# A change to a kernel

A Trainium2 kernel in raw Bass. Each change is traced through the code before it is run; then its result is given, and at the end why.

## The inputs

From the reference program:

~~~python
kernel_name = 'mk_metaformer_d1_conv_nchw512_r4_11ce72'
~~~

The reference program's inputs, by name, type and shape:

~~~text
x: float32 [4, 128, 16, 16]
L0_conv_gamma: float32 [128]
L0_conv_beta: float32 [128]
L0_conv_Wqkv: float32 [384, 128]
L0_conv_bqkv: float32 [384]
L0_conv_Wproj: float32 [128, 128]
L0_conv_bproj: float32 [128]
L0_ffn_qidx: int32 [128, 128]
L0_ffn_scales: float32 [1024]
L0_ffn_W: float32 [128, 128]
~~~

## The kernel

This version passes the check below.

~~~python
from contextlib import ExitStack
import concourse.bass as bass
from concourse import mybir
ALU = mybir.AluOpType
ACT = mybir.ActivationFunctionType
AX_X = mybir.AxisListType.X
F32 = mybir.dt.float32
I32 = mybir.dt.int32
NF4 = [-1.0, -0.6961928009986877, -0.5250730514526367, -0.39491748809814453, -0.28444138169288635,
       -0.18477343022823334, -0.09105003625154495, 0.0, 0.07958029955625534, 0.16093020141124725,
       0.24611230194568634, 0.33791524171829224, 0.44070982933044434, 0.5626170039176941,
       0.7229568362236023, 1.0]
NF4_BLOCK = 16
EPS_CHANNEL = 1e-6
EPS_ATTN = 1e-5
EPS_FFN = 1e-5
def metaformer_kernel(nc, x, gamma, beta, wqkv, bqkv, wproj, bproj, qidx, scales, wffn, out):
    B, C, HH, WW = x.shape
    T = HH * WW
    NH = 8
    D = C // NH
    P = 128
    NT = T // P
    GH = 4
    R = P // GH
    NG = NH // GH
    NGRP = B * NG
    NB = B * NH
    NJ = T // R
    NE = 12
    L = B - 1
    assert C == P and NT == 2 and D == 16 and T == 256 and R == 2 * D and B == 4
    MROW = (D, 0)
    x_v = x.rearrange("b c h w -> b c (h w)")
    out_v = out.rearrange("b c h w -> b c (h w)")
    col = lambda v: v.rearrange("(c a) -> c a", a=1)
    with ExitStack() as ctx:
        def sb(name, shape, dt=F32):
            return ctx.enter_context(nc.sbuf_tensor(name, shape, dt))
        def pb(name, shape):
            return ctx.enter_context(nc.psum_tensor(name, shape, F32))
        def sem(name):
            return ctx.enter_context(nc.semaphore(name))
        xs = sb("xs", [P, B, T])
        xb = sb("xb", [P, B, T])
        ident, cmat, avg = sb("ident", [P, P]), sb("cmat", [P, P]), sb("avg", [P, P])
        gcol, bcol, bpcol = sb("gcol", [P, 1]), sb("bcol", [P, 1]), sb("bpcol", [P, 1])
        braw, bsum = sb("braw", [P, 3]), sb("bsum", [P, 3])
        mask, ones = sb("mask", [P, NG]), sb("ones", [P, NG])
        bpv = sb("bpv", [P, 1])
        Q, K, V = range(3)
        bqk = sb("bqk", [P, 2, NG])
        wqkv_n = sb("wqkv_n", [P, 3, C])
        wproj_n, wffn_n = sb("wproj_n", [P, C]), sb("wffn_n", [P, C])
        wqk_t = sb("wqk_t", [P, 2, C])
        wv_t = sb("wv_t", [P, C])
        wx_t = sb("wx_t", [P, 2, C])
        wproj_t, wffn_t = wx_t[:, 0, :], wx_t[:, 1, :]
        qidx_i, qidx_f = sb("qidx_i", [P, C], I32), sb("qidx_f", [P, C])
        scale_s = sb("scale_s", [P, C // NF4_BLOCK])
        pick = sb("pick", [P, len(NF4), C])
        lora_s = sb("lora_s", [P, C // NF4_BLOCK, NF4_BLOCK])
        lora_m, lora_c = sb("lora_m", [P, 2]), sb("lora_c", [P, C])
        w2c_t = sb("w2c_t", [P, C])
        wl_t = sb("wl_t", [P, C])
        eps1, eps2 = sb("eps1", [P, 1]), sb("eps2", [P, 1])
        sq1, ln1v, rs1 = sb("sq1", [P, B, T]), sb("ln1v", [P, B, T]), sb("rs1", [P, B, T])
        tc = sb("tc", [P, B, T])
        qt = sb("qt", [P, B, NG, T])
        kt = sb("kt", [P, B, NG, T])
        vp = sb("vp", [P, B, NT, NH, R])
        mx = sb("mx", [P, NB, NT])
        ex = sb("ex", [P, NE, NT, T])
        ob = sb("ob", [P, B, NG, NJ, R])
        rden = sb("rden", [P, B, NJ, NG])
        on = sb("on", [P, B, NJ, NG, D])
        ot = sb("ot", [P, B, T])
        x1c = sb("x1c", [P, B, T])
        sq2, ln2v, rs2 = sb("sq2", [P, B, T]), sb("ln2v", [P, B, T]), sb("rs2", [P, B, T])
        fr = sb("fr", [P, B, T])
        res = sb("res", [P, B, T])
        S0, S1, S2, E0, E1, OB, MA, MB = (pb(n, [P, 2 * T]) for n in ("S0", "S1", "S2", "E0", "E1", "OB", "MA", "MB"))
        x_in = [sem(f"x_in{b}") for b in range(B)]
        wqkv_in, affine_in, braw_in = sem("wqkv_in"), sem("affine_in"), sem("braw_in")
        wproj_in, wffn_in, nf4_in, bproj_in = sem("wproj_in"), sem("wffn_in"), sem("nf4_in"), sem("bproj_in")
        avg_ok, fill_ok, ident_ok, cmat_ok, eps_ok = (sem(n) for n in ("avg_ok", "fill_ok", "ident_ok", "cmat_ok", "eps_ok"))
        vones_ok, mask_ok, bsum_ok, bqk_ok = (sem(n) for n in ("vones_ok", "mask_ok", "bsum_ok", "bqk_ok"))
        pe_bb, pe_bpv, bpv_ok, xb_ok = (sem(n) for n in ("pe_bb", "pe_bpv", "bpv_ok", "xb_ok"))
        nf4_step, lora_ok = sem("nf4_step"), sem("lora_ok")
        pe_w, wqk_ok, wv_ok, pe_wx, wx_ok = (sem(n) for n in ("pe_w", "wqk_ok", "wv_ok", "pe_wx", "wx_ok"))
        lora_step, pe_w2c, w2c_ok = sem("lora_step"), sem("pe_w2c"), sem("w2c_ok")
        pe_wl, wl_ok = sem("pe_wl"), sem("wl_ok")
        pe_c1, sq1_ok, pe_v1, ln1_ok, rs1_ok, tc_ok = (
            sem(n) for n in ("pe_c1", "sq1_ok", "pe_v1", "ln1_ok", "rs1_ok", "tc_ok"))
        pe_k, pe_q, k_ok, k1_ok, q_ok, pe_v, v_ok = (
            sem(n) for n in ("pe_k", "pe_q", "k_ok", "k1_ok", "q_ok", "pe_v", "v_ok"))
        pe_max, max_ok = sem("pe_max"), sem("max_ok")
        m_in = [sem(f"m_in{g}") for g in range(NGRP)]
        pe_s, ex_ok, pe_av, ob_ok = sem("pe_s"), sem("ex_ok"), sem("pe_av"), sem("ob_ok")
        rden_ok, on_ok, ot_ok = sem("rden_ok"), sem("on_ok"), sem("ot_ok")
        pe_x1, x1_ok, pe_c2, sq2_ok, pe_v2, ln2_ok, rs2_ok = (
            sem(n) for n in ("pe_x1", "x1_ok", "pe_c2", "sq2_ok", "pe_v2", "ln2_ok", "rs2_ok"))
        pe_f, fr_ok, res_ok, stored = (sem(n) for n in ("pe_f", "fr_ok", "res_ok", "stored"))
        (last_ex, last_av, last_ob, last_rden, last_on, last_ot, last_c2, last_sq, last_v2, last_ln, last_rs,
         last_x1, last_x1c, last_f, last_fr, last_res) = (sem("last_" + n) for n in (
             "ex", "av", "ob", "rden", "on", "ot", "c2", "sq", "v2", "ln", "rs", "x1", "x1c", "f", "fr", "res"))
        UNITS = (NB - 2 * GH) // 2
        FIRST_LATE = NB - 2 * GH
        def max_heads(u):
            return (2 * GH + 2 * u, 2 * GH + 2 * u + 1)
        def exp_heads(u):
            g, r = divmod(u, 2)
            return (GH * g + 2, GH * g + 3) if r == 0 else (GH * g, GH * g + 1)
        EXP_ORDER = [v for u in range(UNITS) for v in exp_heads(u)] + list(range(FIRST_LATE, NB))
        EXP_AT = {v: n for n, v in enumerate(EXP_ORDER)}
        def max_bank(v):
            return (S0, S1, S2, OB)[v % GH] if v < 2 * GH else (S0, S1, S2)[(v - 2 * GH) % 3]
        def max_before(v):
            return v - GH if v < 2 * GH + 3 else v - 3
        def exp_bank(n):
            return (E0, E1)[n % 2] if n < FIRST_LATE else (S0, E0, E1, S1, S2, S0, E0, E1)[n - FIRST_LATE]
        CENTER1, VAR1 = (None, None, None, 0), (None, None, None, 1)
        KQ, VAL = (None, None, 1, 3), (None, 3, 5, 9)
        DIVIDE, PROJ = (4, 8), (5, 9)
        CENTER2, VAR2, GATE = (7, 10), (9, 11), (11,)
        W2C, WL = 7, 11
        LATE_G, LATE_B = NGRP - 3, L - 1
        def av_at(u):
            g, r = divmod(u - 2, 2)
            return g if r == 0 and 0 <= g < LATE_G else None
        def due(units, u):
            return units.index(u) if u in units else None
        def front(b):
            return (E0, E1, E0, OB)[b]
        LA, LX, LG = (S1, E0), (OB, S2), (S0, E1)
        def qv_bank(b):
            return OB if b == L else MA
        def x1_bank(b):
            return S1 if b == LATE_B else MB
        block = ctx.enter_context(nc.Block())
        @block.sync
        def _(sp):
            sp.dma_start(xs[:, 0, 0:P], x_v[0][:, 0:P]).then_inc(x_in[0], 16)
            sp.dma_start(wqkv_n[:, :, :], wqkv.rearrange("(a p) c -> p a c", p=P)).then_inc(wqkv_in, 16)
            sp.dma_start(xs[:, 1, :], x_v[1]).then_inc(x_in[1], 16)
            with nc.allow_non_contiguous_dma(reason="small vectors, one element per partition"):
                for part in (Q, K, V):
                    sp.dma_start(braw[:, part:part + 1],
                                 bqkv.rearrange("(h p d a) -> p h d a", h=NH, p=3, a=1)[part]).then_inc(braw_in, 16)
            sp.dma_start(xs[:, 2, :], x_v[2]).then_inc(x_in[2], 16)
            sp.dma_start(wproj_n[:, :], wproj).then_inc(wproj_in, 16)
            sp.dma_start(wffn_n[:, :], wffn).then_inc(wffn_in, 16)
            sp.dma_start(qidx_i[:, :], qidx).then_inc(nf4_in, 16)
            sp.dma_start(scale_s[:, :], scales.rearrange("(o j) -> o j", o=P)).then_inc(nf4_in, 16)
            sp.dma_start(xs[:, 3, :], x_v[3]).then_inc(x_in[3], 16)
            with nc.allow_non_contiguous_dma(reason="the maxima, one element per partition, into rows"):
                for v in range(NB):
                    g, i = divmod(v, GH)
                    b, gi = divmod(g, NG)
                    row = R * i + MROW[gi]
                    sp.wait_ge(max_ok, v + 1)
                    sp.dma_start(qt[row:row + 1, b, gi, :], mx[:, v, :]).then_inc(m_in[g], 16)
            for b in range(L):
                sp.wait_ge(res_ok, b + 1)
                sp.dma_start(out_v[b], res[:, b, :]).then_inc(stored, 16)
            for t in range(NT):
                sp.wait_ge(last_res, t + 1)
                sp.dma_start(out_v[L][:, t * P:(t + 1) * P], res[:, L, t * P:(t + 1) * P]).then_inc(stored, 16)
            sp.wait_ge(stored, 16 * (L + NT))
        @block.gpsimd
        def _(pool):
            pool.wait_ge(fill_ok, 1)
            pool.affine_select(out=cmat[:, :], in_=cmat[:, :], compare_op=ALU.not_equal, fill=1.0 - 1.0 / C, base=0,
                               pattern=[[-1, P]], channel_multiplier=1).then_inc(cmat_ok, 1)
            pool.wait_ge(fill_ok, 2)
            pool.affine_select(out=ident[:, :], in_=ident[:, :], compare_op=ALU.not_equal, fill=1.0, base=0,
                               pattern=[[-1, P]], channel_multiplier=1).then_inc(ident_ok, 1)
            with nc.allow_non_contiguous_dma(reason="small vectors, one element per partition"):
                pool.dma_start(bpcol[:, :], col(bproj)).then_inc(bproj_in, 16)
            pool.memset(vp[:, :, :, :, D:R].rearrange("p b t h r -> p (b t h) r"), 1.0).then_inc(vones_ok, 1)
            pool.wait_ge(nf4_in, 32)
            pool.tensor_copy(qidx_f[:, :], qidx_i[:, :]).then_inc(nf4_step, 1)
            pool.wait_ge(nf4_step, 1)
            for k, value in enumerate(NF4):
                pool.tensor_scalar(pick[:, k, :], qidx_f[:, :], float(k), value, ALU.is_equal, ALU.mult).then_inc(nf4_step, 1)
            pool.wait_ge(bpv_ok, 1)
            for b in range(B):
                pool.wait_ge(x_in[b], 32 if b == 0 else 16)
                pool.tensor_scalar(xb[:, b, :], xs[:, b, :], bpv[:, 0:1], None, ALU.add).then_inc(xb_ok, 1)
            n, half = 1 + len(NF4), len(NF4) // 2
            while half:
                pool.wait_ge(nf4_step, n)
                pool.tensor_tensor(pick[:, 0:half, :], pick[:, 0:half, :], pick[:, half:2 * half, :], ALU.add).then_inc(nf4_step, 1)
                n, half = n + 1, half // 2
            pool.wait_ge(nf4_step, n)
            pool.tensor_tensor(lora_s[:, :, :], pick[:, 0, :].rearrange("o (j k) -> o j k", k=NF4_BLOCK),
                               scale_s[:, :].unsqueeze(2).to_broadcast([P, C // NF4_BLOCK, NF4_BLOCK]),
                               ALU.mult).then_inc(lora_ok, 1)
            for b in range(L):
                pool.wait_ge(fr_ok, b + 1)
                pool.tensor_tensor(res[:, b, :], fr[:, b, :], x1c[:, b, :], ALU.add).then_inc(res_ok, 1)
        @block.scalar
        def _(act):
            act.preload_act_table_set("natural_log_exp_and_others")
            with nc.allow_non_contiguous_dma(reason="small vectors, one element per partition"):
                act.dma_start(xs[:, 0, P:T], x_v[0][:, P:T]).then_inc(x_in[0], 16)
                act.dma_start(bcol[:, :], col(beta)).then_inc(affine_in, 16)
                act.dma_start(gcol[:, :], col(gamma)).then_inc(affine_in, 16)
            act.wait_ge(eps_ok, 2)
            def square1(b):
                act.wait_ge(pe_c1, b + 1)
                act.activation(sq1[:, b, :], front(b)[:, 0:T], ACT.Square).then_inc(sq1_ok, 1)
            def rstd1(b):
                act.wait_ge(pe_v1, b + 1)
                act.activation(ln1v[:, b, :], front(b)[:, T:2 * T], ACT.Ln, bias=eps1[:, 0:1], scale=1.0 + EPS_ATTN).then_inc(ln1_ok, 1)
                act.wait_ge(ln1_ok, b + 1)
                act.activation(rs1[:, b, :], ln1v[:, b, :], ACT.Exp, scale=-0.5).then_inc(rs1_ok, 1)
            def keep_q(b, groups=range(NG)):
                act.wait_ge(pe_q, b + 1)
                for gi in groups:
                    act.activation(qt[:, b, gi, :], qv_bank(b)[:, T:2 * T], ACT.Identity, bias=bqk[:, Q, gi:gi + 1],
                                   scale=mask[:, gi:gi + 1]).then_inc(q_ok, 1)
            def keep_k1(groups):
                act.wait_ge(pe_k, 2)
                for gi in groups:
                    act.activation(kt[:, 1, gi, :], MB[:, 0:T], ACT.Identity, bias=bqk[:, K, gi:gi + 1],
                                   scale=mask[:, gi:gi + 1]).then_inc(k1_ok, 1)
            def keep_v(b):
                act.wait_ge(pe_v, b + 1)
                if b == 0:
                    act.wait_ge(vones_ok, 1)
                act.activation(vp[:, b, :, :, 0:D].rearrange("p t h d -> p (t h) d"),
                               qv_bank(b)[:, 0:T].rearrange("p (x d) -> p x d", d=D), ACT.Copy).then_inc(v_ok, 1)
            def exponential(v):
                n = EXP_AT[v]
                act.wait_ge(pe_s, n + 1)
                if v >= NE:
                    act.wait_ge(pe_av, (v - NE) // GH + 1)
                act.activation(ex[:, v % NE, :, :].rearrange("p t q -> p (t q)"), exp_bank(n)[:, :], ACT.Exp,
                               scale=float(D) ** -0.5).then_inc(ex_ok, 1)
            def exponential_half(v, h):
                n = EXP_AT[v]
                act.wait_ge(pe_s, n + 1)
                act.wait_ge(pe_av, (v - NE) // GH + 1)
                act.activation(ex[:, v % NE, :, h * P:(h + 1) * P],
                               exp_bank(n)[:, :].rearrange("p (t q) -> p t q", t=NT)[:, :, h * P:(h + 1) * P], ACT.Exp,
                               scale=float(D) ** -0.5).then_inc(last_ex, 1)
            def square2(b):
                act.wait_ge(pe_c2, b + 1)
                act.activation(sq2[:, b, :], MA[:, 0:T], ACT.Square).then_inc(sq2_ok, 1)
            def rstd2(b):
                act.wait_ge(pe_v2, b + 1)
                act.activation(ln2v[:, b, :], MA[:, T:2 * T], ACT.Ln, bias=eps2[:, 0:1]).then_inc(ln2_ok, 1)
                act.wait_ge(ln2_ok, b + 1)
                act.activation(rs2[:, b, :], ln2v[:, b, :], ACT.Exp, scale=-0.5).then_inc(rs2_ok, 1)
            square1(0)
            rstd1(0)
            square1(1)
            act.wait_ge(bqk_ok, 2)
            keep_q(0)
            rstd1(1)
            square1(2)
            keep_v(0)
            rstd1(2)
            keep_q(1, (0,))
            keep_k1((0,))
            act.wait_ge(pe_wx, 1)
            act.activation(wx_t[:, :, :].rearrange("c a o -> c (a o)"), E1[:, 0:T], ACT.Copy).then_inc(wx_ok, 1)
            keep_q(1, (1,))
            keep_k1((1,))
            for u in range(UNITS):
                for v in exp_heads(u):
                    exponential(v)
                b = due(VAR2, u)
                if b is not None:
                    rstd2(b)
                b = due(VAL, u)
                if b is not None:
                    keep_v(b)
                if u == 0:
                    act.wait_ge(pe_bpv, 1)
                    act.wait_ge(bproj_in, 16)
                    act.activation(bpv[:, :], MA[:, 0:1], ACT.Identity, bias=bpcol[:, 0:1]).then_inc(bpv_ok, 1)
                b = due(CENTER1, u)
                if b is not None:
                    square1(b)
                b = due(VAR1, u)
                if b is not None:
                    rstd1(b)
                b = due(KQ, u)
                if b is not None:
                    keep_q(b)
                b = due(CENTER2, u)
                if b is not None:
                    square2(b)
            for v in range(FIRST_LATE, FIRST_LATE + GH):
                exponential(v)
            for h in range(NT):
                for v in range(FIRST_LATE + GH, NB):
                    exponential_half(v, h)
            square2(2)
            def last_square(t):
                act.wait_ge(last_c2, t + 1)
                act.activation(sq2[:, L, t * P:(t + 1) * P], LX[t][:, 0:P], ACT.Square).then_inc(last_sq, 1)
            def last_log(t):
                act.wait_ge(last_v2, t + 1)
                act.activation(ln2v[:, L, t * P:(t + 1) * P], LX[t][:, T:T + P], ACT.Ln, bias=eps2[:, 0:1]).then_inc(last_ln, 1)
            def last_rstd(t):
                act.wait_ge(last_ln, t + 1)
                act.activation(rs2[:, L, t * P:(t + 1) * P], ln2v[:, L, t * P:(t + 1) * P], ACT.Exp, scale=-0.5).then_inc(last_rs, 1)
            rstd2(2)
            last_square(0)
            last_square(1)
            last_log(0)
            last_rstd(0)
            last_log(1)
            last_rstd(1)
        @block.vector
        def _(dve):
            dve.memset(avg[:, :], 1.0 / C).then_inc(avg_ok, 1)
            dve.memset(cmat[:, :], -1.0 / C).then_inc(fill_ok, 1)
            dve.memset(ident[:, :], 0.0).then_inc(fill_ok, 1)
            dve.memset(eps1[:, :], EPS_ATTN * EPS_CHANNEL).then_inc(eps_ok, 1)
            dve.memset(eps2[:, :], EPS_FFN).then_inc(eps_ok, 1)
            dve.wait_ge(ident_ok, 1)
            dve.tensor_reduce(mask[:, :], ident[:, :].rearrange("p (i g d) -> p g i d", i=GH, g=NG), mybir.AxisListType.XY,
                              ALU.add).then_inc(mask_ok, 1)
            for gi in range(NG):
                dve.tensor_reduce(ones[:, gi:gi + 1], ident[:, MROW[gi]:P:R], AX_X, ALU.add).then_inc(mask_ok, 1)
            wt = S2[:, 0:3 * C].rearrange("c (h p d) -> c p h d", h=NH, p=3)
            dve.wait_ge(pe_w, 1)
            dve.tensor_copy(wqk_t[:, :, :].rearrange("c a (h d) -> c a h d", d=D), wt[:, Q:K + 1]).then_inc(wqk_ok, 1)
            dve.tensor_copy(wv_t[:, :].rearrange("c (h d) -> c h d", d=D), wt[:, V]).then_inc(wv_ok, 1)
            def scale1(b):
                dve.wait_ge(rs1_ok, b + 1)
                if b == 0:
                    dve.wait_ge(affine_in, 32)
                dve.scalar_tensor_tensor(tc[:, b, :], front(b)[:, 0:T], gcol[:, 0:1], rs1[:, b, :],
                                         ALU.mult, ALU.mult).then_inc(tc_ok, 1)
            def keep_k(b):
                dve.wait_ge(pe_k, b + 1)
                for gi in range(NG):
                    dve.tensor_scalar(kt[:, b, gi, :], MB[:, 0:T], mask[:, gi:gi + 1], bqk[:, K, gi:gi + 1],
                                      ALU.mult, ALU.add).then_inc(k_ok, 1)
            def maximum(v):
                dve.wait_ge(pe_max, v + 1)
                dve.tensor_reduce(mx[:, v, :], max_bank(v)[:, :].rearrange("p (t k) -> p t k", t=NT),
                                  AX_X, ALU.max, negate=True).then_inc(max_ok, 1)
            def turn_o(g):
                b, gi = divmod(g, NG)
                dve.wait_ge(pe_av, g + 1)
                dve.transpose(ob[:, b, gi, :, :].rearrange("p j e -> p (j e)"),
                              OB[:, gi * T:(gi + 1) * T]).then_inc(ob_ok, 1)
            def divide(b):
                dve.wait_ge(ob_ok, NG * (b + 1))
                dve.reciprocal(rden[:, b, :, :], ob[:, b, :, :, D].rearrange("p g j -> p j g")).then_inc(rden_ok, 1)
                dve.wait_ge(rden_ok, b + 1)
                dve.tensor_tensor(on[:, b, :, :, :], ob[:, b, :, :, 0:D].rearrange("p g j d -> p j g d"),
                                  rden[:, b, :, :].unsqueeze(3).to_broadcast([P, NJ, NG, D]), ALU.mult).then_inc(on_ok, 1)
                dve.wait_ge(on_ok, b + 1)
                dve.transpose(ot[:, b, :], on[:, b, :, :, :].rearrange("p j g d -> p (j g d)")).then_inc(ot_ok, 1)
            def keep_x1(b):
                dve.wait_ge(pe_x1, b + 1)
                dve.wait_ge(xb_ok, b + 1)
                dve.tensor_tensor(x1c[:, b, :], x1_bank(b)[:, 0:T], xb[:, b, :], ALU.add).then_inc(x1_ok, 1)
            def scale2(b):
                dve.wait_ge(pe_f, b + 1)
                dve.wait_ge(rs2_ok, b + 1)
                dve.tensor_tensor(fr[:, b, :], MB[:, T:2 * T], rs2[:, b, :], ALU.mult).then_inc(fr_ok, 1)
            dve.wait_ge(pe_bb, 1)
            dve.wait_ge(braw_in, 48)
            dve.tensor_tensor(bsum[:, :], S1[:, 0:3], braw[:, :], ALU.add).then_inc(bsum_ok, 1)
            dve.wait_ge(bsum_ok, 1)
            dve.wait_ge(mask_ok, 3)
            dve.tensor_scalar(bqk[:, Q, :], mask[:, :], bsum[:, Q:Q + 1], None, ALU.mult).then_inc(bqk_ok, 1)
            dve.scalar_tensor_tensor(bqk[:, K, :], mask[:, :], bsum[:, K:K + 1], ones[:, :], ALU.mult, ALU.add).then_inc(bqk_ok, 1)
            scale1(0)
            dve.wait_ge(bqk_ok, 2)
            keep_k(0)
            for v in (0, 1):
                maximum(v)
            scale1(1)
            for v in (2, 3):
                maximum(v)
            scale1(2)
            for v in range(GH, 2 * GH):
                maximum(v)
            for u in range(UNITS):
                for v in max_heads(u):
                    maximum(v)
                b = due(KQ, u)
                if b is not None:
                    keep_k(b)
                b = due(VAR1, u)
                if b is not None:
                    scale1(b)
                g = av_at(u)
                if g is not None:
                    turn_o(g)
                if u == W2C - 1:
                    dve.wait_ge(lora_ok, 1)
                    dve.tensor_reduce(lora_m[:, 0:1], lora_s[:, :, :].rearrange("o j k -> o (j k)"), AX_X,
                                      ALU.add).then_inc(lora_step, 1)
                    dve.wait_ge(lora_step, 1)
                    dve.tensor_scalar(lora_m[:, 1:2], lora_m[:, 0:1], 1.0 / C, None, ALU.mult).then_inc(lora_step, 1)
                    dve.wait_ge(lora_step, 2)
                    dve.tensor_scalar(lora_c[:, :], lora_s[:, :, :].rearrange("o j k -> o (j k)"), lora_m[:, 1:2], None,
                                      ALU.subtract).then_inc(lora_step, 1)
                b = due(DIVIDE, u)
                if b is not None:
                    divide(b)
                b = due(GATE, u)
                if b is not None:
                    scale2(b)
                b = due(PROJ, u)
                if b is not None:
                    keep_x1(b)
                if u == W2C:
                    dve.wait_ge(pe_w2c, 1)
                    dve.tensor_copy(w2c_t[:, :], OB[:, 0:C]).then_inc(w2c_ok, 1)
            dve.wait_ge(pe_wl, 1)
            dve.tensor_copy(wl_t[:, :], OB[:, 0:C]).then_inc(wl_ok, 1)
            turn_o(LATE_G)
            divide(LATE_B)
            scale2(1)
            keep_x1(LATE_B)
            turn_o(LATE_G + 1)
            H = NJ // NT
            for t in range(NT):
                j = slice(t * H, (t + 1) * H)
                dve.wait_ge(last_av, t + 1)
                dve.transpose(ob[:, L, 1, j, :].rearrange("p j e -> p (j e)"),
                              LA[t][:, 0:P]).then_inc(last_ob, 1)
                dve.wait_ge(last_ob, t + 1)
                dve.wait_ge(ob_ok, NGRP - 1)
                dve.reciprocal(rden[:, L, j, :], ob[:, L, :, j, D].rearrange("p g j -> p j g")).then_inc(last_rden, 1)
                dve.wait_ge(last_rden, t + 1)
                dve.tensor_tensor(on[:, L, j, :, :], ob[:, L, :, j, 0:D].rearrange("p g j d -> p j g d"),
                                  rden[:, L, j, :].unsqueeze(3).to_broadcast([P, H, NG, D]), ALU.mult).then_inc(last_on, 1)
                dve.wait_ge(last_on, t + 1)
                dve.transpose(ot[:, L, t * P:(t + 1) * P], on[:, L, j, :, :].rearrange("p j g d -> p (j g d)")).then_inc(last_ot, 1)
            for t in range(NT):
                dve.wait_ge(last_x1, t + 1)
                dve.tensor_tensor(x1c[:, L, t * P:(t + 1) * P], LG[t][:, 0:P], xb[:, L, t * P:(t + 1) * P],
                                  ALU.add).then_inc(last_x1c, 1)
                if t == 0:
                    scale2(2)
            for t in range(NT):
                dve.wait_ge(last_f, t + 1)
                dve.wait_ge(last_rs, t + 1)
                dve.tensor_tensor(fr[:, L, t * P:(t + 1) * P], LG[t][:, T:T + P], rs2[:, L, t * P:(t + 1) * P],
                                  ALU.mult).then_inc(last_fr, 1)
                dve.wait_ge(last_fr, t + 1)
                dve.wait_ge(last_x1c, t + 1)
                dve.tensor_tensor(res[:, L, t * P:(t + 1) * P], fr[:, L, t * P:(t + 1) * P], x1c[:, L, t * P:(t + 1) * P],
                                  ALU.add).then_inc(last_res, 1)
        @block.tensor
        def _(pe):
            free = {}
            def take(bank, sem_, value):
                if bank.name in free:
                    pe.wait_ge(*free[bank.name])
                free[bank.name] = (sem_, value)
            def turn(dst, src):
                return pe.transpose(dst, src, ident[:, :])
            def keep_warm(n):
                for _ in range(n):
                    pe.matmul(S0[:, 0:P], avg[:, :], avg[:, :], start=True, stop=True)
            def center1(b):
                pe.wait_ge(x_in[b], 32 if b == 0 else 16)
                if b == L:
                    pe.wait_ge(max_ok, 2 * GH)
                take(front(b), tc_ok, b + 1)
                pe.matmul(front(b)[:, 0:T], cmat[:, :], xs[:, b, :], start=True, stop=True).then_inc(pe_c1, 1)
            def var1(b):
                pe.wait_ge(sq1_ok, b + 1)
                pe.matmul(front(b)[:, T:2 * T], avg[:, :], sq1[:, b, :], start=True, stop=True).then_inc(pe_v1, 1)
            def project_k(b):
                pe.wait_ge(tc_ok, b + 1)
                if b == 1:
                    take(MB, k1_ok, NG)
                else:
                    take(MB, k_ok, NG * max(b, 1))
                pe.matmul(MB[:, 0:T], wqk_t[:, K, :], tc[:, b, :], start=True, stop=True).then_inc(pe_k, 1)
            def project_q(b):
                pe.wait_ge(tc_ok, b + 1)
                take(qv_bank(b), q_ok, NG * (b + 1))
                pe.matmul(qv_bank(b)[:, T:2 * T], wqk_t[:, Q, :], tc[:, b, :], start=True, stop=True).then_inc(pe_q, 1)
            def values_of(b):
                take(qv_bank(b), v_ok, b + 1)
                for t in range(NT):
                    last = pe.matmul(qv_bank(b)[:, t * C:(t + 1) * C], tc[:, b, t * P:(t + 1) * P],
                                     wv_t[:, :], start=True, stop=True)
                last.then_inc(pe_v, 1)
            def score_max(v, t):
                g, i = divmod(v, GH)
                b, gi = divmod(g, NG)
                r, n = R * i, (D, R)[gi]
                if t == 0:
                    if v >= GH:
                        pe.wait_ge(max_ok, max_before(v) + 1)
                    if i == 0:
                        if b == 1:
                            pe.wait_ge(k1_ok, gi + 1)
                        else:
                            pe.wait_ge(k_ok, NG * max(b - 1, 0) + gi + 1)
                        pe.wait_ge(q_ok, g + 1)
                last = pe.matmul(max_bank(v)[:, t * T:(t + 1) * T], qt[r:r + n, b, gi, t:T:NT], kt[r:r + n, b, gi, :],
                                 start=True, stop=True)
                if t == NT - 1:
                    last.then_inc(pe_max, 1)
            def score_exp(v, t):
                g, i = divmod(v, GH)
                b, gi = divmod(g, NG)
                r, n = R * i, (D + 1, R)[gi]
                at = EXP_AT[v]
                if t == 0:
                    if at % GH == 0:
                        pe.wait_ge(m_in[g], 16 * GH)
                    if at == 0:
                        pe.wait_ge(tc_ok, 3)
                    elif at == 1:
                        pe.wait_ge(wx_ok, 1)
                    elif at < FIRST_LATE:
                        pe.wait_ge(ex_ok, at - 1)
                    elif at == FIRST_LATE:
                        pe.wait_ge(max_ok, NB - 2)
                    elif at < FIRST_LATE + 3:
                        pe.wait_ge(ex_ok, at - 2)
                    elif at < FIRST_LATE + 5:
                        pe.wait_ge(max_ok, NB + at - FIRST_LATE - 4)
                    else:
                        pe.wait_ge(ex_ok, at - 4)
                last = pe.matmul(exp_bank(at)[:, t * T:(t + 1) * T], kt[r:r + n, b, gi, t * P:(t + 1) * P],
                                 qt[r:r + n, b, gi, :], start=True, stop=True)
                if t == NT - 1:
                    last.then_inc(pe_s, 1)
            def weigh(g):
                b, gi = divmod(g, NG)
                pe.wait_ge(ex_ok, GH * (g + 1))
                pe.wait_ge(v_ok, b + 1)
                take(OB, ob_ok, g + 1)
                for t in range(NT):
                    for i in range(GH):
                        last = pe.matmul(OB[R * i:R * i + R, gi * T:(gi + 1) * T], vp[:, b, t, NG * i + gi, :],
                                         ex[:, (GH * g + i) % NE, t, :], start=(t == 0), stop=(t == NT - 1))
                last.then_inc(pe_av, 1)
            def weigh_last(h):
                q = slice(h * P, (h + 1) * P)
                pe.wait_ge(last_ex, GH * (h + 1))
                for t in range(NT):
                    for i in range(GH):
                        last = pe.matmul(LA[h][R * i:R * i + R, 0:P], vp[:, L, t, NG * i + 1, :],
                                         ex[:, (NB - GH + i) % NE, t, q], start=(t == 0), stop=(t == NT - 1))
                last.then_inc(last_av, 1)
            def project_o(b):
                pe.wait_ge(ot_ok, b + 1)
                if b == LATE_B:
                    pe.wait_ge(ex_ok, FIRST_LATE + GH)
                take(x1_bank(b), x1_ok, b + 1)
                pe.matmul(x1_bank(b)[:, 0:T], wproj_t, ot[:, b, :], start=True, stop=True).then_inc(pe_x1, 1)
            def center2(b):
                pe.wait_ge(x1_ok, b + 1)
                take(MA, sq2_ok, b + 1)
                pe.matmul(MA[:, 0:T], cmat[:, :], x1c[:, b, :], start=True, stop=True).then_inc(pe_c2, 1)
            def var2(b):
                pe.wait_ge(sq2_ok, b + 1)
                take(MA, rs2_ok, b + 1)
                pe.matmul(MA[:, T:2 * T], avg[:, :], sq2[:, b, :], start=True, stop=True).then_inc(pe_v2, 1)
            def feed(b):
                pe.wait_ge(w2c_ok, 1)
                take(MB, fr_ok, b + 1)
                pe.matmul(MB[:, T:2 * T], w2c_t[:, :], x1c[:, b, :], start=True, stop=True).then_inc(pe_f, 1)
            pe.wait_ge(avg_ok, 1)
            keep_warm(4)
            pe.wait_ge(cmat_ok, 1)
            center1(0)
            pe.wait_ge(wqkv_in, 16)
            pe.wait_ge(ident_ok, 1)
            for a in range(3):
                last = turn(S2[:, a * C:(a + 1) * C], wqkv_n[:, a, :])
            last.then_inc(pe_w, 1)
            var1(0)
            keep_warm(1)
            pe.wait_ge(affine_in, 32)
            pe.wait_ge(wqk_ok, 1)
            for part in (Q, K):
                pe.matmul(S1[:, part:part + 1], wqk_t[:, part, :], bcol[:, :], start=True, stop=True)
            pe.wait_ge(wv_ok, 1)
            pe.matmul(S1[:, V:V + 1], wv_t[:, :], bcol[:, :], start=True, stop=True).then_inc(pe_bb, 1)
            center1(1)
            project_q(0)
            project_k(0)
            var1(1)
            center1(2)
            for t in range(NT):
                for v in range(GH):
                    score_max(v, t)
            pe.wait_ge(wv_ok, 1)
            values_of(0)
            var1(2)
            for t in range(NT):
                for v in (4, 5):
                    score_max(v, t)
            project_k(1)
            project_q(1)
            pe.wait_ge(wproj_in, 16)
            pe.wait_ge(wffn_in, 16)
            take(E1, wx_ok, 1)
            turn(E1[:, 0:C], wproj_n[:, :])
            turn(E1[:, C:2 * C], wffn_n[:, :]).then_inc(pe_wx, 1)
            for t in range(NT):
                for v in (6, 7):
                    score_max(v, t)
            for u in range(UNITS):
                for t in range(NT):
                    for v in max_heads(u):
                        score_max(v, t)
                    for v in exp_heads(u):
                        score_exp(v, t)
                g = av_at(u)
                if g is not None:
                    weigh(g)
                b = due(VAR2, u)
                if b is not None:
                    var2(b)
                b = due(VAL, u)
                if b is not None:
                    values_of(b)
                if u == 0:
                    pe.wait_ge(wx_ok, 1)
                    pe.wait_ge(bsum_ok, 1)
                    take(MA, bpv_ok, 1)
                    pe.matmul(MA[:, 0:1], wproj_t, bsum[:, V:V + 1], start=True, stop=True).then_inc(pe_bpv, 1)
                b = due(CENTER1, u)
                if b is not None:
                    center1(b)
                b = due(VAR1, u)
                if b is not None:
                    var1(b)
                b = due(KQ, u)
                if b is not None:
                    project_k(b)
                    project_q(b)
                if u == W2C:
                    pe.wait_ge(lora_step, 3)
                    take(OB, w2c_ok, 1)
                    pe.matmul(OB[:, 0:C], lora_c[:, :], wffn_t, start=True, stop=True).then_inc(pe_w2c, 1)
                b = due(GATE, u)
                if b is not None:
                    feed(b)
                b = due(PROJ, u)
                if b is not None:
                    project_o(b)
                b = due(CENTER2, u)
                if b is not None:
                    center2(b)
                if u == WL:
                    take(OB, wl_ok, 1)
                    pe.matmul(OB[:, 0:C], wproj_n[:, :], cmat[:, :], start=True, stop=True).then_inc(pe_wl, 1)
            for t in range(NT):
                for v in range(FIRST_LATE, FIRST_LATE + GH):
                    score_exp(v, t)
            weigh(LATE_G)
            feed(1)
            for t in range(NT):
                for v in range(FIRST_LATE + GH, NB):
                    score_exp(v, t)
            project_o(LATE_B)
            weigh(LATE_G + 1)
            pe.wait_ge(x1_ok, LATE_B + 1)
            weigh_last(0)
            center2(LATE_B)
            pe.wait_ge(xb_ok, B)
            take(OB, last_res, NT)
            pe.matmul(LX[0][:, 0:P], cmat[:, :], xb[:, L, 0:P], start=True, stop=False)
            weigh_last(1)
            var2(LATE_B)
            pe.matmul(LX[1][:, 0:P], cmat[:, :], xb[:, L, P:T], start=True, stop=False)
            def last_center(t):
                pe.wait_ge(last_ot, t + 1)
                pe.matmul(LX[t][:, 0:P], wl_t[:, :], ot[:, L, t * P:(t + 1) * P], start=False, stop=True).then_inc(last_c2, 1)
            def last_project(t):
                pe.matmul(LG[t][:, 0:P], wproj_t, ot[:, L, t * P:(t + 1) * P], start=True, stop=True).then_inc(last_x1, 1)
            def last_var(t):
                pe.wait_ge(last_sq, t + 1)
                pe.matmul(LX[t][:, T:T + P], avg[:, :], sq2[:, L, t * P:(t + 1) * P], start=True, stop=True).then_inc(last_v2, 1)
            def last_feed(t):
                pe.wait_ge(last_x1c, t + 1)
                pe.matmul(LG[t][:, T:T + P], w2c_t[:, :], x1c[:, L, t * P:(t + 1) * P], start=True, stop=True).then_inc(last_f, 1)
            pe.wait_ge(wl_ok, 1)
            last_center(0)
            last_project(0)
            feed(LATE_B)
            last_center(1)
            last_var(0)
            last_project(1)
            last_feed(0)
            last_var(1)
            last_feed(1)
_INS = ['x', 'L0_conv_gamma', 'L0_conv_beta', 'L0_conv_Wqkv', 'L0_conv_bqkv', 'L0_conv_Wproj', 'L0_conv_bproj',
        'L0_ffn_qidx', 'L0_ffn_scales', 'L0_ffn_W']
def kernel(**inputs):
    import numpy as _np
    import concourse.bacc as _bacc
    from concourse import mybir as _mybir
    from concourse.bass_utils import run_bass_kernel_spmd as _run
    nc = _bacc.Bacc("TRN2", target_bir_lowering=False, num_devices=1)
    arrays, args = {}, []
    for name in _INS:
        a = _np.ascontiguousarray(inputs[name])
        arrays[f"in_{name}_dram"] = a
        args.append(nc.dram_tensor(f"in_{name}_dram", a.shape, _mybir.dt.from_np(a.dtype), kind="ExternalInput").ap())
    shape = inputs['x'].shape
    out = nc.dram_tensor("out_0_dram", shape, _mybir.dt.float32, kind="ExternalOutput").ap()
    metaformer_kernel(nc, *args, out)
    r = _run(nc, [arrays], core_ids=[0])
    return r.results[0]["out_0_dram"]
~~~

## The check

Each version is built for the chip and then run in the instruction-level simulator with its race detector on. The run must end, and the outputs must be finite and agree with the reference within bounds. A version can fail by a data race, a semaphore race, a deadlock, NaN or inf, wrong values, a read of memory that it has not written, or a refusal by the build. The simulator fills memory that was never written with NaN and refuses most reads of bytes that still belong to an earlier tile. The race detector takes semaphore waits and drains, with what follows from them, as order. Queue order serves between TensorE's matmuls and transposes, except in the row-tile case below; on another engine it does not order a compute instruction's write after an earlier compute instruction's read, whatever the distance. It also counts as data races, when nothing orders them, two engines on one PSUM bank and 32-partition quadrant, reads included; two matmuls from different row tiles of one tiling mode into one bank and quadrant; and two Pool instructions in which different Q7 cores both read or both write the same 16 partitions, the cores being counted from each operand's start partition. A wait on an engine's compute instruction covers its earlier compute instructions. Most reads of SBUF or PSUM bytes last written under another tensor's name are refused, padding included.

## Change 1, to the kernel above

~~~diff
--- before.py
+++ after.py
@@ -133,6 +133,7 @@
         def front(b):
             return (E0, E1, E0, OB)[b]
         LA, LX, LG = (S1, E0), (OB, S2), (S0, E1)
+        LV, LF = MA[:, 0:T], OB[:, T:2 * T]
         def qv_bank(b):
             return OB if b == L else MA
         def x1_bank(b):
@@ -163,10 +164,9 @@
             for b in range(L):
                 sp.wait_ge(res_ok, b + 1)
                 sp.dma_start(out_v[b], res[:, b, :]).then_inc(stored, 16)
-            for t in range(NT):
-                sp.wait_ge(last_res, t + 1)
-                sp.dma_start(out_v[L][:, t * P:(t + 1) * P], res[:, L, t * P:(t + 1) * P]).then_inc(stored, 16)
-            sp.wait_ge(stored, 16 * (L + NT))
+            sp.wait_ge(last_res, 1)
+            sp.dma_start(out_v[L], res[:, L, :]).then_inc(stored, 16)
+            sp.wait_ge(stored, 16 * B)
         @block.gpsimd
         def _(pool):
             pool.wait_ge(fill_ok, 1)
@@ -248,9 +248,10 @@
             def square2(b):
                 act.wait_ge(pe_c2, b + 1)
                 act.activation(sq2[:, b, :], MA[:, 0:T], ACT.Square).then_inc(sq2_ok, 1)
-            def rstd2(b):
+            def log2(b):
                 act.wait_ge(pe_v2, b + 1)
                 act.activation(ln2v[:, b, :], MA[:, T:2 * T], ACT.Ln, bias=eps2[:, 0:1]).then_inc(ln2_ok, 1)
+            def exp2(b):
                 act.wait_ge(ln2_ok, b + 1)
                 act.activation(rs2[:, b, :], ln2v[:, b, :], ACT.Exp, scale=-0.5).then_inc(rs2_ok, 1)
             square1(0)
@@ -273,7 +274,8 @@
                     exponential(v)
                 b = due(VAR2, u)
                 if b is not None:
-                    rstd2(b)
+                    log2(b)
+                    exp2(b)
                 b = due(VAL, u)
                 if b is not None:
                     keep_v(b)
@@ -302,19 +304,14 @@
             def last_square(t):
                 act.wait_ge(last_c2, t + 1)
                 act.activation(sq2[:, L, t * P:(t + 1) * P], LX[t][:, 0:P], ACT.Square).then_inc(last_sq, 1)
-            def last_log(t):
-                act.wait_ge(last_v2, t + 1)
-                act.activation(ln2v[:, L, t * P:(t + 1) * P], LX[t][:, T:T + P], ACT.Ln, bias=eps2[:, 0:1]).then_inc(last_ln, 1)
-            def last_rstd(t):
-                act.wait_ge(last_ln, t + 1)
-                act.activation(rs2[:, L, t * P:(t + 1) * P], ln2v[:, L, t * P:(t + 1) * P], ACT.Exp, scale=-0.5).then_inc(last_rs, 1)
-            rstd2(2)
+            log2(2)
             last_square(0)
+            exp2(2)
             last_square(1)
-            last_log(0)
-            last_rstd(0)
-            last_log(1)
-            last_rstd(1)
+            act.wait_ge(last_v2, NT)
+            act.activation(ln2v[:, L, :], LV, ACT.Ln, bias=eps2[:, 0:1]).then_inc(last_ln, 1)
+            act.wait_ge(last_ln, 1)
+            act.activation(rs2[:, L, :], ln2v[:, L, :], ACT.Exp, scale=-0.5).then_inc(last_rs, 1)
         @block.vector
         def _(dve):
             dve.memset(avg[:, :], 1.0 / C).then_inc(avg_ok, 1)
@@ -445,15 +442,12 @@
                                   ALU.add).then_inc(last_x1c, 1)
                 if t == 0:
                     scale2(2)
-            for t in range(NT):
-                dve.wait_ge(last_f, t + 1)
-                dve.wait_ge(last_rs, t + 1)
-                dve.tensor_tensor(fr[:, L, t * P:(t + 1) * P], LG[t][:, T:T + P], rs2[:, L, t * P:(t + 1) * P],
-                                  ALU.mult).then_inc(last_fr, 1)
-                dve.wait_ge(last_fr, t + 1)
-                dve.wait_ge(last_x1c, t + 1)
-                dve.tensor_tensor(res[:, L, t * P:(t + 1) * P], fr[:, L, t * P:(t + 1) * P], x1c[:, L, t * P:(t + 1) * P],
-                                  ALU.add).then_inc(last_res, 1)
+            dve.wait_ge(last_f, NT)
+            dve.wait_ge(last_rs, 1)
+            dve.tensor_tensor(fr[:, L, :], LF, rs2[:, L, :], ALU.mult).then_inc(last_fr, 1)
+            dve.wait_ge(last_fr, 1)
+            dve.wait_ge(last_x1c, NT)
+            dve.tensor_tensor(res[:, L, :], fr[:, L, :], x1c[:, L, :], ALU.add).then_inc(last_res, 1)
         @block.tensor
         def _(pe):
             free = {}
@@ -662,21 +656,21 @@
                 for v in range(FIRST_LATE, FIRST_LATE + GH):
                     score_exp(v, t)
             weigh(LATE_G)
-            feed(1)
             for t in range(NT):
                 for v in range(FIRST_LATE + GH, NB):
                     score_exp(v, t)
+            feed(1)
             project_o(LATE_B)
             weigh(LATE_G + 1)
             pe.wait_ge(x1_ok, LATE_B + 1)
             weigh_last(0)
             center2(LATE_B)
-            pe.wait_ge(xb_ok, B)
-            take(OB, last_res, NT)
-            pe.matmul(LX[0][:, 0:P], cmat[:, :], xb[:, L, 0:P], start=True, stop=False)
             weigh_last(1)
-            var2(LATE_B)
-            pe.matmul(LX[1][:, 0:P], cmat[:, :], xb[:, L, P:T], start=True, stop=False)
+            def open_center(t):
+                if t == 0:
+                    pe.wait_ge(xb_ok, B)
+                    pe.wait_ge(ob_ok, NGRP - 1)
+                pe.matmul(LX[t][:, 0:P], cmat[:, :], xb[:, L, t * P:(t + 1) * P], start=True, stop=False)
             def last_center(t):
                 pe.wait_ge(last_ot, t + 1)
                 pe.matmul(LX[t][:, 0:P], wl_t[:, :], ot[:, L, t * P:(t + 1) * P], start=False, stop=True).then_inc(last_c2, 1)
@@ -684,16 +678,21 @@
                 pe.matmul(LG[t][:, 0:P], wproj_t, ot[:, L, t * P:(t + 1) * P], start=True, stop=True).then_inc(last_x1, 1)
             def last_var(t):
                 pe.wait_ge(last_sq, t + 1)
-                pe.matmul(LX[t][:, T:T + P], avg[:, :], sq2[:, L, t * P:(t + 1) * P], start=True, stop=True).then_inc(last_v2, 1)
+                pe.wait_ge(ln2_ok, L)
+                pe.matmul(LV[:, t * P:(t + 1) * P], avg[:, :], sq2[:, L, t * P:(t + 1) * P], start=True, stop=True).then_inc(last_v2, 1)
             def last_feed(t):
                 pe.wait_ge(last_x1c, t + 1)
-                pe.matmul(LG[t][:, T:T + P], w2c_t[:, :], x1c[:, L, t * P:(t + 1) * P], start=True, stop=True).then_inc(last_f, 1)
+                pe.wait_ge(last_sq, 1)
+                pe.matmul(LF[:, t * P:(t + 1) * P], w2c_t[:, :], x1c[:, L, t * P:(t + 1) * P], start=True, stop=True).then_inc(last_f, 1)
+            var2(LATE_B)
+            open_center(0)
             pe.wait_ge(wl_ok, 1)
             last_center(0)
             last_project(0)
+            open_center(1)
+            last_var(0)
             feed(LATE_B)
             last_center(1)
-            last_var(0)
             last_project(1)
             last_feed(0)
             last_var(1)
~~~

### Trace

1. The diff in order:
 - New views `LV = MA[:, 0:T]` and `LF = OB[:, T:2 * T]`.
 - SP: one store of `res[:, L, :]` after `last_res` 1; final `stored` wait is `16 * B`.
 - ACT: `rstd2` split into `log2` and `exp2`; both called in the unit loop.
 - ACT tail: `log2(2)`, `last_square(0)`, `exp2(2)`, `last_square(1)`, then one Ln over `LV` and one Exp over T columns.
 - DVE tail: one multiply from `LF`, one add into `res[:, L, :]`.
 - PE: `feed(1)` moved behind the scores of heads 28 to 31.
 - PE: the inline openings and `take(OB, last_res, NT)` become `open_center(t)`; `var2(LATE_B)` moves.
 - PE: `last_var` targets MA with an `ln2_ok` wait; `last_feed` targets OB with a `last_sq` wait; tail order altered.

2. Constants: B=4, L=3, NB=32, NGRP=8, FIRST_LATE=24, UNITS=12, LATE_G=5, LATE_B=2, NT=2, P=128, T=256. LA=(S1,E0), LX=(OB,S2), LG=(S0,E1).

3. Views. Both banks are allocated before the line, and slicing a slice has the form already used by `x_v[0][:, 0:P]` and `exp_bank(n)[:, :].rearrange(...)[:, :, ...]`. `LV[:, 128:256]` is MA columns 128..255; `LF[:, 128:256]` is OB columns 384..511. Each output stays in its 2 KiB bank.

4. Store. `stored` receives 3x16 from `range(L)` plus 16, which is 64 = 16*4. `last_res` is incremented once by the add covering both halves. Both counts agree.

5. ACT split. In units 9 and 11 the pair runs in the old order. In the tail, `log2(2)` takes `ln2_ok` to 3, and `exp2(2)` still waits `ln2_ok` 3 before reading `ln2v[:, 2, :]`. The square between them writes `sq2[:, 3, 0:128]`, disjoint. Nothing named `rstd2` remains called: the loop call and the tail call were both replaced.

6. Move of `feed(1)`. Could the scores before it depend on it? Position 28 waits `m_in[7]` 64 and `max_ok` 32, both served by maxima inside DVE's unit loop. Positions 29, 30, 31 wait `ex_ok` 25, 26, 27; ACT produces those needing `pe_av` at most (27-12)//4+1 = 4. DVE meanwhile may stop at `scale2(1)` on `pe_f` 2, after `turn_o(5)` and `divide(2)`; the scores need neither. Half exponentials need `pe_av` 5, given by `weigh(4)` in unit 10. `feed(1)` takes MB, waiting `fr_ok` 1 from `scale2(0)` in unit 11. Then `project_o(2)` waits `ot_ok` 3 and DVE reaches `keep_x1(2)`. No cycle.

7. OB opening. The removed `take` waited the holder set by `weigh(6)`, namely `ob_ok` 7. `open_center(0)` has `pe.wait_ge(ob_ok, NGRP - 1)`, also 7, so `turn_o(6)` has finished reading `OB[:, 0:T]`; `turn_o(5)` is earlier. `xb_ok` 4 covers `xb[:, 3, :]`. The `wl_t` copy from OB lies before `turn_o(5)` on DVE, and a wait on an engine's compute instruction covers its earlier compute instructions.

8. S2 opening. Its last reader is the half exponential of head 28. `weigh_last(1)`, ahead of it on PE, waits `last_ex` 8, all eight halves. The same wait frees S0 (head 29) for `last_project(0)`, E0 (head 30) for `weigh_last(1)`, and E1 (head 31) for `last_project(1)`. S1 for `weigh_last(0)` is guarded by `x1_ok` 3.

9. Accumulation bits. The Trainium skill's PSUM page says a starting matmul clears the bits of the whole bank over the quadrants written, so does any start fall inside an open group?
 - OB: `open_center(0)`, then `last_center(0)` with `start=False`; between them only a wait. `last_feed(0)` starts in OB afterwards.
 - S2: `open_center(1)`, then `last_var(0)` in MA, `feed(2)` in MB, `last_center(1)` in S2. None of the middle ones writes S2.
 - The second `last_feed` and second `last_var` clear bits, not data, so columns of the first half keep their results.

10. MA hazard. `center2(2)` takes MA after `rs2_ok` 2. `var2(2)` waits `sq2_ok` 3, then writes `MA[:, T:2T]`; `log2(2)` reads it. Could `last_var(0)` write MA during that read? `pe.wait_ge(ln2_ok, L)` is `ln2_ok` 3, exactly the completion of `log2(2)`. `exp2(2)` reads SBUF only. After that, ACT returns to MA only behind `last_v2` 2, which both halves must reach.

11. OB hazard in the tail. ACT's `last_square(0)` reads `OB[:, 0:P]` while `last_feed(0)` would write columns 256..383 of the same bank. `pe.wait_ge(last_sq, 1)` precedes it, so the bank and quadrant are free. DVE reads LF only after `last_f` 2. No ACT access to OB is left: `last_square(1)` reads S2. Bank exclusion holds.

12. LG banks. DVE reads `S0[:, 0:P]` after `last_x1` 1 and `E1[:, 0:P]` after `last_x1` 2; PE no longer writes either afterwards.

13. MB. `feed(2)` waits `fr_ok` 2 through `take`, the read by `scale2(1)`. `x1c[:, 2, :]` is behind `x1_ok` 3.

14. Progress through the tail. DVE yields `last_ot` 1 and 2 without needing the final stages. PE: `last_center(0)` gives `last_c2` 1; ACT squares, `last_sq` 1; `last_var(0)` passes; `feed(2)` gives `pe_f` 3. DVE at t=0 does x1c, then `scale2(2)` needing `rs2_ok` 3: `exp2(2)` sits after only `last_square(0)`. PE goes on to `last_center(1)`, `last_project(1)`, and DVE's second x1c gives `last_x1c` 2. `last_var(1)` has `last_sq` 2; `last_feed(1)` completes. ACT's Ln and Exp give `last_rs` 1. No wait looks back at a later producer.

15. Values. DVE waits `last_f` 2, `last_rs` 1, `last_fr` 1, `last_x1c` 2 before each use. `ln2v`, `rs2`, `fr` and `res` at index L are full 256-column slices written once under their own names. The arithmetic is the old one over wider operands, at most one PSUM input each.

16. Weighing. No fault was found. The riskiest new access is `last_feed(0)` writing OB beside ACT's square of the same bank, closed by `pe.wait_ge(last_sq, 1)`; its partner in MA is closed by `pe.wait_ge(ln2_ok, L)`. The forecast is that the version passes.

Verdict before the run: it passes the check (chance of passing: 95 in 100).

### Result

The version passed the check.

## Why change 1 passed

A near version failed with a data race:

~~~text
PsumBankConflict: PSUM bank conflict (core 0): DVE READ(MB) and the earlier PE WRITE(MB) both use PSUM bank 7, partitions 0-31, and nothing orders them: the earlier instruction is PE instruction #260 and engine DVE is only synchronized with PE instructions through #257.
Prior Instruction I-1015 :  PE Matmult wait:S[last_x1c]>=1 out=[dt.float32@MB_set:[[512, 128], [1, 128]]] in=[dt.float32@x1c_set+768:[[1024, 128], [1, 128]], dt.float32@w2c_t_set:[[128, 128], [1, 128]]] start_tensor_calc=True stop_tensor_calc=True tile_size=(128, 128) tile_position=(0, 0)  update:S[last_f]++1
[cut]
~~~

From that version to this one:

~~~diff
--- before.py
+++ after.py
@@ -134,5 +134,5 @@
             return (E0, E1, E0, OB)[b]
         LA, LX, LG = (S1, E0), (OB, S2), (S0, E1)
-        LV, LF = MA[:, 0:T], MB[:, 0:T]
+        LV, LF = MA[:, 0:T], OB[:, T:2 * T]
         def qv_bank(b):
             return OB if b == L else MA
@@ -679,7 +679,9 @@
             def last_var(t):
                 pe.wait_ge(last_sq, t + 1)
+                pe.wait_ge(ln2_ok, L)
                 pe.matmul(LV[:, t * P:(t + 1) * P], avg[:, :], sq2[:, L, t * P:(t + 1) * P], start=True, stop=True).then_inc(last_v2, 1)
             def last_feed(t):
                 pe.wait_ge(last_x1c, t + 1)
+                pe.wait_ge(last_sq, 1)
                 pe.matmul(LF[:, t * P:(t + 1) * P], w2c_t[:, :], x1c[:, L, t * P:(t + 1) * P], start=True, stop=True).then_inc(last_f, 1)
             var2(LATE_B)
~~~

The exposed place is the bank for the last image's feed product. The near version had `LF = MB[:, 0:T]`. Its message names the PE write by `wait:S[last_x1c]>=1`, `update:S[last_f]++1` and a 128-column MB output: `last_feed(0)`.

DVE's MB read is very likely `scale2(2)`, which reads `MB[:, T:2 * T]` after `pe_f` 3. DVE issues it after the x1c add that raises `last_x1c` to 1, so that wait cannot cover it. Counting back from #260 over `last_project(1)` and `last_center(1)` gives #257 for `feed(LATE_B)`, exactly how far DVE was synchronized. Different columns do not help: the stated check and the Trainium skill's PSUM page both go by bank and quadrant.

`LF = OB[:, T:2 * T]` leaves MB to `feed` and `scale2`. OB's remaining reader is ACT's `last_square(0)` on `OB[:, 0:P]`, and `pe.wait_ge(last_sq, 1)` orders it before `last_feed(0)`. The opened sum in OB is closed by `last_center(0)` earlier on PE, so the new `start=True` clears no bits still needed.

For MA, `last_var(0)` already waits `last_sq` 1, and ACT issues `log2(2)` before that square. Since a wait on an engine's compute instruction covers its earlier compute instructions, `pe.wait_ge(ln2_ok, L)` repeats an order already present.

The trace in hindsight. Step 11 decided it: it names ACT's read of OB, the PE write to the same bank, and the `last_sq` wait between them. Recounted: `ob_ok` 7 in step 7, `last_ex` 8 in step 8, `fr_ok` 2 in step 13, and `stored` 64 in step 4 all agree with the code. Steps 10 and 16 credit `ln2_ok` 3 with guarding MA; that wait does order the read, though `last_sq` 1 covers it as well. Step 13 checks only the `feed(2)` side of MB and does not mention that keeping LF out of MB matters, which the near run shows. The result settles the progress questions of steps 6 and 14 for the simulator; a chip run is not run.

To carry over. When a late matmul result is moved into another PSUM bank, list every other engine's accesses of that whole bank, other columns included, and check for each that the matmul is ordered behind it, as by a wait on a compute instruction of that engine at or after it and not on one which that engine issues before it, or that the access itself waits for the matmul.
